# A change to a kernel

A Trainium2 kernel in raw Bass. Each change is traced through the code before it is run; then its result is given, and at the end why.

## The inputs

From the reference program:

~~~python
kernel_name = 'mk_gnn_resnorm_d2_gnn_r8_0d7f06'
~~~

The reference program's inputs, by name, type and shape:

~~~text
x: float32 [12500, 128]
src: int32 [212500]
dst: int32 [212500]
edge_attr_128: float32 [212500, 128]
L0_gnn_WQ: float32 [128, 128]
L0_gnn_WK: float32 [128, 128]
L0_gnn_WV: float32 [128, 128]
L0_gnn_WE: float32 [128, 128]
L0_gnn_bn_gamma: float32 [128]
L0_gnn_bn_beta: float32 [128]
L1_gnn_W: float32 [128, 128]
L1_gnn_att_src: float32 [128]
L1_gnn_att_dst: float32 [128]
L1_gnn_bias_gat: float32 [128]
L1_gnn_W1: float32 [128, 128]
L1_gnn_b1: float32 [128]
L1_gnn_g1: float32 [128]
L1_gnn_be1: float32 [128]
L1_gnn_W2: float32 [128, 128]
L1_gnn_b2: float32 [128]
L1_gnn_g2: float32 [128]
L1_gnn_be2: float32 [128]
~~~

## The kernel

This version passes the check below. Parts that the changes do not touch are left out, as marked.

~~~python
from contextlib import ExitStack
import concourse.bass as bass
from concourse import mybir
F32 = mybir.dt.float32
I32 = mybir.dt.int32
ALU = mybir.AluOpType
ACT = mybir.ActivationFunctionType
AX = mybir.AxisListType.X
P = 128
D = 128
H = 8
DH = D // H
N = 12500
E = 212500
G = 512
NG = -(-N // G)
NP = NG * G
T = G // P
CE = 512
K = CE // P
U, V = 4, 8
# ... lines 22 to 34 left out
LEAD = 2
# ... lines 36 to 43 left out
class Steps:
    def __init__(self, eng, sem, start=0):
        self.eng, self.sem, self.start, self.n = eng, sem, start, 0
    def ordered(self, ins):
        self.n += 1
        ins.then_inc(self.sem, 1)
        self.eng.wait_ge(self.sem, self.start + self.n)
def alone(eng, passed):
    eng.sem_inc(passed, 1)
def lead(eng, sems, by):
    for sem in sems:
        eng.sem_inc(sem, by)
def counted(nc, ctx, m, name):
    m["used"].append(ctx.enter_context(nc.semaphore(name)))
    return m["used"][-1]
def over_groups(eng, body):
    with eng.Fori(0, NG // 2) as turn:
# ... lines 61 to 66 stand in the diff
            body(turn * slots + u, u, False)
    for u in range(slots):
        body(last - slots + u, u, True)
def over_far_windows(eng, m, body):
    most = eng.value_load(m["base_row"][FAR_ROW:FAR_ROW + 1, NC:NC + 1], min_val=0, max_val=N - 1)
    with eng.If(most >= W):
        with eng.register() as visit:
            eng.reg_mov(visit, 0)
            def windows(c):
                reach = eng.value_load(m["base_row"][FAR_ROW:FAR_ROW + 1, bass.ds(c, 1)], min_val=0, max_val=N - 1)
                with eng.If(reach >= W):
                    with eng.Fori(1, reach // W + 1) as j:
                        eng.reg_add(visit, visit, 1)
                        body(c, j, eng.snap(visit, min_val=1, max_val=NC * SHIFTS))
            with eng.Fori(0, NC - 1) as c:
                windows(c)
            windows(NC - 1)
def window_base(nc, eng, m, c, j):
    base = eng.value_load(m["base_row"][0:1, bass.ds(c, 1)], min_val=0, max_val=N - 1)
    return nc.s_assert_within(base + j * W, 0, N - 1, skip_runtime_bounds_check_because="j*64 is at most the chunk's "
                              "largest destination less base[c]")
def at(i, n):
    return bass.ds(i * n, n)
# ... lines 90 to 96 left out
def build(nc, x, src, dst_rows, dst_cols, edges, weights, vectors, out):
    with ExitStack() as ctx:
        def sb(name, shape, dt=F32):
            return ctx.enter_context(nc.sbuf_tensor(name, shape, dt))
# ... lines 101 to 114 left out
        m["acc"] = sb("acc", [P, 3, NP])
# ... lines 116 to 119 left out
        m["ident"] = sb("ident", [P, P])
# ... lines 121 to 123 left out
        m["passed"] = ctx.enter_context(nc.semaphore("passed"))
        m["power"] = sb("power", [P, T])
# ... lines 126 to 133 left out
def prologue(nc, m, dst_rows, dst_cols, weights, vectors):
    with ExitStack() as ctx:
# ... lines 136 to 140 left out
        rows = m["acc"][0:CR, 0, 0:CJ * CE].rearrange("p (j e) -> p j e", e=CE)
        low = m["acc"][0:CR, 1, 0:CJ * CE].rearrange("p (j e) -> p j e", e=CE)
        rows_i = m["acc"][0:CR, 2, 0:CJ * CE].bitcast(I32).rearrange("p (j e) -> p j e", e=CE)
        cols_i = m["acc"][:, 0, CJ * CE:CJ * CE + NC * K].bitcast(I32).rearrange("p (c k) -> p c k", k=K)
# ... lines 145 to 170 left out
        def _(pool):
            nc.gpsimd.memset(m["ident"][:], 0.0).then_inc(ident_zero, 1)
            pool.wait_ge(ident_zero, 1)
            nc.gpsimd.affine_select(out=m["ident"][:], in_=m["ident"][:], compare_op=ALU.not_equal, fill=1.0,
# ... lines 175 to 182 left out
        def _(dve):
            do = Steps(dve, step).ordered
# ... lines 185 to 203 left out
def project(nc, m, x):
    with ExitStack() as ctx:
        sem = lambda name: counted(nc, ctx, m, name)
        sb = lambda name, shape, dt=F32: ctx.enter_context(nc.sbuf_tensor(name, shape, dt))
        ps = lambda name, shape: ctx.enter_context(nc.psum_tensor(name, shape, F32))
        x_in = [sem(f"x_in{s}") for s in range(2)]
        stored = [sem(f"qkv_stored{s}") for s in range(2)]
        turned, copied, kept = sem("x_turned"), sem("xt_copied"), sem("xt_kept")
        projected, q_out, kv_out = sem("projected"), sem("q_out"), sem("kv_out")
        xn = sb("xn", [P, 2, T, D])
        xt = sb("xt", [P, 2, G])
        q = sb("q", [P, 2, T, D])
        kv = sb("kv", [P, 2, T, 2 * D])
        ps_xt = ps("ps_xt", [P, 2, G])
        ps_qkv = ps("ps_qkv", [P, T, G])
        xg = x.rearrange("(g k p) d -> g p k d", k=T, p=P)
        qg = m["q_table"].rearrange("(g k p) d -> g p k d", k=T, p=P)
        kvg = m["kv_table"].rearrange("(g k p) d -> g p k d", k=T, p=P)
        wqkv = m["w"][:, WQ:WV + 1, :].rearrange("p a d -> p (a d)")
        block = ctx.enter_context(nc.Block())
        @block.sync
        def _(sp):
            lead(sp, [*stored], DMA_LEAD)
            for s in range(2):
                sp.dma_start(xn[:, s], xg[s]).then_inc(x_in[s], 16)
            def body(g, s, ahead):
# ... lines 230 to 238 stand in the diff
                body(turn * 2 + 1, 1, True)
            for g in range(NG - 3, NG):
                body(g, g % 2, g + 2 < NG)
            sp.wait_ge(stored[0], 32 * (NG // 2 + 1) + DMA_LEAD)
            sp.wait_ge(stored[1], 32 * (NG // 2) + DMA_LEAD)
# ... lines 244 to 282 stand in the diff
        sem = lambda name: counted(nc, ctx, m, name)
        sb = lambda name, shape, dt=F32: ctx.enter_context(nc.sbuf_tensor(name, shape, dt))
        ps = lambda name, shape: ctx.enter_context(nc.psum_tensor(name, shape, F32))
        src_in = [sem(f"src_in{u}") for u in range(U)]
        edge_in = [sem(f"edge_in{u}") for u in range(U)]
        kv_in = [sem(f"kv_in{u}") for u in range(U)]
        hot_ready, turned, copied = sem("hot_ready"), sem("edges_turned"), sem("edges_copied")
# ... lines 290 to 295 left out
        kv = sb("kv_g", [P, U, K, 2 * D])
# ... lines 297 to 302 left out
        ps_eat = ps("ps_eat", [P, CE])
        ps_hott = ps("ps_hott", [P, CE])
        ps_eh = ps("ps_eh", [P, 2, K, D])
        ps_q = ps("ps_q", [P, 2, K, D])
        ps_sum = ps("ps_sum", [P, 2, CE])
# ... lines 308 to 311 left out
        acc = m["acc"]
        @block.sync
        def _(sp):
            def load_src(c, u):
                sp.dma_start(idx[:, u], row(src_c, c)).then_inc(src_in[u], 16)
            def load_edges(c, u, last=False):
                if last:
# ... lines 319 to 330 left out
            def body(c, u, peeled):
                sp.wait_ge(turned, c + 1)
                load_edges(c + U, u, peeled and c + U == NC - 1)
                sp.wait_ge(spread, c + 1 + LEAD)
                load_window(c + U, u)
                sp.wait_ge(kv_in[u], landed(c, u, 16 * K, U))
                load_src(c + U, u)
            over_chunks(sp, body, NC - U, U)
        @block.gpsimd
        def _(pool):
            def gather(c, u):
                pool.wait_ge(src_in[u], landed(c, u, 16, U))
                alone(pool, m["passed"])
                for k in range(K):
                    nc.gpsimd.indirect_dma_start(
                        out=kv[:, u, k], out_offset=None, in_=m["kv_table"],
# ... lines 347 to 349 left out
            def body(c, u, peeled):
                pool.wait_ge(summed, c + 1 + LEAD)
                gather(c + U, u)
            over_chunks(pool, body, NC - U, U)
        @block.tensor
        def _(pe):
            lead(pe, [spread, summed], LEAD)
            def turn(c, u):
                pe.wait_ge(edge_in[u], landed(c, u, 32, U))
                pe.wait_ge(hot_ready, c + 1)
                pe.wait_ge(copied, c + LEAD)
                for k in range(K):
                    nc.tensor.transpose(ps_eat[:, at(k, P)], ea[:, u, k], m["ident"][:])
                for k in range(K):
                    mm = nc.tensor.transpose(ps_hott[0:W, at(k, P)], hot[:, u, k], m["ident"][:])
                mm.then_inc(turned, 1)
            def spread_out(c, u, first=False):
                b = u % 2
                pe.wait_ge(copied, c + 1 + LEAD)
                if not first:
                    pe.wait_ge(gated, c - 1 + LEAD)
                for k in range(K):
                    nc.tensor.matmul(ps_q[:, b, k], hott[:, b, at(k, P)], qw[:, u], start=True, stop=True)
                for k in range(K):
                    mm = nc.tensor.matmul(ps_eh[:, b, k], eat[:, b, at(k, P)], m["w"][:, WE], start=True, stop=True)
                mm.then_inc(spread, 1)
            def sum_up(c, u):
                b = u % 2
                pe.wait_ge(valued, c + 1)
                for k in range(K):
                    nc.tensor.matmul(ps_sum[:, b, 0:W], kv[:, u, k, D:2 * D], hot[:, u, k], start=(k == 0), stop=(k == K - 1))
                for k in range(K):
                    mm = nc.tensor.matmul(ps_sum[:, b, W:2 * W], pex[:, b, k], hot[:, u, k],
                                          start=(k == 0), stop=(k == K - 1))
                mm.then_inc(summed, 1)
            turn(0, 0)
            turn(1, 1)
            spread_out(0, 0, True)
            def body(c, u, peeled):
                if not (peeled and c + 2 >= NC):
                    turn(c + 2, (u + 2) % U)
                if not (peeled and c + 1 >= NC):
                    spread_out(c + 1, (u + 1) % U)
                sum_up(c, u)
            over_chunks(pe, body, NC, U)
        @block.scalar
        def _(act):
            lead(act, [copied], LEAD)
            def copy_out(c, u, first=False):
                b = u % 2
                act.wait_ge(turned, c + 1)
                if not first:
                    act.wait_ge(spread, c - 1 + LEAD)
                nc.scalar.copy(eat[:, b], ps_eat[:])
                nc.scalar.copy(hott[:, b], ps_hott[0:W, :]).then_inc(copied, 1)
            def weigh(c, u, first=False):
# ... lines 406 to 409 left out
                nc.scalar.activation(pex[:, b].rearrange("p k (h d) -> p (k h) d", d=DH),
                                     score[:, b].unsqueeze(2).to_broadcast([P, K * H, DH]), ACT.Exp).then_inc(weighed, 1)
# ... lines 412 to 414 left out
            def body(c, u, peeled):
                if not (peeled and c + 2 >= NC):
                    copy_out(c + 2, (u + 2) % U)
                if not (peeled and c + 1 >= NC):
                    weigh(c + 1, (u + 1) % U)
            over_chunks(act, body, NC, U)
        @block.vector
        def _(dve):
# ... lines 423 to 429 left out
            def attend(c, u):
# ... lines 431 to 434 left out
                nc.vector.tensor_tensor(prod[:].rearrange("p (k d) -> p k d", d=D), ps_q[:, b],
                                        kv[:, u, :, 0:D], ALU.mult).then_inc(mult, 1)
# ... lines 437 to 456 left out
            nc.vector.memset(acc[:, 0], 0.0).then_inc(clear, 1)
            nc.vector.memset(acc[:, 1], ATTN_EPS).then_inc(clear, 1)
# ... lines 459 to 464 left out
            def body(c, u, peeled):
                if not (peeled and c + 3 >= NC):
                    one_hot(c + 3, (u + 3) % U)
                if not (peeled and c + 1 >= NC):
                    attend(c + 1, (u + 1) % U)
                add_up(c, u)
                if not (peeled and c + 1 >= NC):
                    value(c + 1, (u + 1) % U)
            over_chunks(dve, body, NC, U)
def far_windows0(nc, m, src, edges):
    with ExitStack() as ctx:
        sem = lambda name: counted(nc, ctx, m, name)
        sb = lambda name, shape, dt=F32: ctx.enter_context(nc.sbuf_tensor(name, shape, dt))
        ps = lambda name, shape: ctx.enter_context(nc.psum_tensor(name, shape, F32))
        cleared = sem("far0_cleared")
        src_in, edge_in, kv_in = sem("far0_src_in"), sem("far0_edge_in"), sem("far0_kv_in")
        hot_ready, turned, copied = sem("far0_hot_ready"), sem("far0_turned"), sem("far0_copied")
# ... lines 482 to 486 left out
        kv = sb("far0_kv", [P, K, 2 * D])
# ... lines 488 to 491 left out
        ps_eat, ps_hott = ps("far0_ps_eat", [P, CE]), ps("far0_ps_hott", [P, CE])
        ps_eh, ps_q, ps_sum = ps("far0_ps_eh", [P, K, D]), ps("far0_ps_q", [P, K, D]), ps("far0_ps_sum", [P, CE])
# ... lines 494 to 498 left out
        def _(sp):
            sp.wait_ge(cleared, 1)
            def body(c, j, visit):
                sp.dma_start(idx[:], row(src_c, c)).then_inc(src_in, 16)
                base = window_base(nc, sp, m, c, j)
                sp.dma_start(qw[:], m["q_table"][bass.ds(base, W), :]).then_inc(edge_in, 16)
                if isinstance(c, int):
                    sp.dma_start(ea[0:LAST // K].rearrange("p k d -> p (k d)"), ea_last).then_inc(edge_in, 16)
                else:
                    sp.dma_start(ea[:].rearrange("p k d -> p (k d)"), row(ea_c, c)).then_inc(edge_in, 16)
                sp.wait_ge(added, visit)
            over_far_windows(sp, m, body)
        @block.gpsimd
        def _(pool):
            def body(c, j, visit):
                pool.wait_ge(src_in, visit * 16)
                alone(pool, m["passed"])
                for k in range(K):
                    nc.gpsimd.indirect_dma_start(
                        out=kv[:, k], out_offset=None, in_=m["kv_table"],
                        in_offset=bass.IndirectOffsetOnAxis(ap=idx[:, k:k + 1], axis=0)).then_inc(kv_in, 16)
            over_far_windows(pool, m, body)
        @block.tensor
        def _(pe):
            def body(c, j, visit):
                pe.wait_ge(edge_in, visit * 32)
                pe.wait_ge(hot_ready, visit)
                for k in range(K):
                    nc.tensor.transpose(ps_eat[:, at(k, P)], ea[:, k], m["ident"][:])
                for k in range(K):
                    mm = nc.tensor.transpose(ps_hott[0:W, at(k, P)], hot[:, k], m["ident"][:])
                mm.then_inc(turned, 1)
                pe.wait_ge(copied, visit)
                alone(pe, m["passed"])
                for k in range(K):
                    nc.tensor.matmul(ps_q[:, k], hott[:, at(k, P)], qw[:], start=True, stop=True)
                for k in range(K):
                    mm = nc.tensor.matmul(ps_eh[:, k], eat[:, at(k, P)], m["w"][:, WE], start=True, stop=True)
                mm.then_inc(spread, 1)
                pe.wait_ge(valued, visit)
                alone(pe, m["passed"])
                for k in range(K):
                    nc.tensor.matmul(ps_sum[:, 0:W], kv[:, k, D:2 * D], hot[:, k], start=(k == 0), stop=(k == K - 1))
                for k in range(K):
                    mm = nc.tensor.matmul(ps_sum[:, W:2 * W], pex[:, k], hot[:, k], start=(k == 0), stop=(k == K - 1))
                mm.then_inc(summed, 1)
            over_far_windows(pe, m, body)
        @block.scalar
        def _(act):
            def body(c, j, visit):
                act.wait_ge(turned, visit)
                nc.scalar.copy(eat[:], ps_eat[:])
                nc.scalar.copy(hott[:], ps_hott[0:W, :]).then_inc(copied, 1)
                act.wait_ge(scored, visit)
                nc.scalar.activation(pex[:].rearrange("p k (h d) -> p (k h) d", d=DH),
                                     score[:].unsqueeze(2).to_broadcast([P, K * H, DH]), ACT.Exp).then_inc(weighed, 1)
            over_far_windows(act, m, body)
        @block.vector
        def _(dve):
            nc.vector.memset(ea[:], 0.0).then_inc(cleared, 1)
            dve.sem_inc(step, 4)
            def body(c, j, visit):
                do = Steps(dve, step, visit * 4).ordered
# ... lines 562 to 569 left out
                do(nc.vector.tensor_tensor(prod[:], ps_q[:], kv[:, :, 0:D], ALU.mult))
                do(nc.vector.tensor_tensor(prod[:], prod[:], ps_eh[:], ALU.mult))
                do(nc.vector.tensor_reduce(score[:], prod[:].rearrange("p k (h d) -> p (k h) d", d=DH), AX, ALU.add))
                nc.vector.tensor_scalar(score[:], score[:], CLIP, -CLIP, ALU.min, ALU.max).then_inc(scored, 1)
                dve.wait_ge(weighed, visit)
                values = kv[:, :, D:2 * D]
                nc.vector.tensor_tensor(values, values, pex[:], ALU.mult).then_inc(valued, 1)
                base = window_base(nc, dve, m, c, j)
                window = m["acc"][:, 0:2, bass.ds(base, W)]
# ... lines 579 to 583 left out
def batch_norm_scale(nc, do, mv, rstd, scale, shift, gamma, beta):
    do(nc.vector.tensor_tensor(scale, rstd, gamma, ALU.mult))
    do(nc.vector.tensor_tensor(shift, mv[:, 0:1], scale, ALU.mult))
    return nc.vector.tensor_tensor(shift, beta, shift, ALU.subtract)
def moments(nc, do, hold, y, stats, mv):
    for k in range(T):
        last = nc.vector.bn_stats(stats[:, k], y[:, k])
    do(last)
    hold()
    for k in range(T):
        last = nc.vector.bn_aggr(mv[:, k], stats[:, k])
    do(last)
    return nc.vector.tensor_scalar(mv[:, :, 1], mv[:, :, 1], NORM_EPS, None, ALU.add)
def one_over_deviation(nc, out, var, power):
    return nc.gpsimd.tensor_tensor(out, var, power, ALU.pow)
def nodes0(nc, m):
    with ExitStack() as ctx:
        sem = lambda name: counted(nc, ctx, m, name)
        sb = lambda name, shape, dt=F32: ctx.enter_context(nc.sbuf_tensor(name, shape, dt))
        ps = lambda name, shape: ctx.enter_context(nc.psum_tensor(name, shape, F32))
        wt_turned, wt_copied, wa_made, wa_ready = sem("wt_turned"), sem("wt_copied"), sem("wa_made"), sem("wa_ready")
        h_step, scale_ready, ones_set = sem("h_step"), sem("scale_ready"), sem("ones_set")
        bn_var, bn_dev, ln_var, ln_dev = sem("bn_var"), sem("bn_dev"), sem("ln_var"), sem("ln_dev")
        den_out, den_in, inverted, inv_out = sem("den_out"), sem("den_in"), sem("inverted"), sem("inv_out")
        inv_in = [sem(f"inv_in{piece}") for piece in range(len(PIECES))]
        hn_ready, y_ready, y_turned = sem("hn_ready"), sem("y_ready"), sem("y_turned")
        ln_step, ln_ready, x1_ready = sem("ln_step"), sem("ln_ready"), sem("x1_ready")
        x1_turned, x1t_ready, multiplied = sem("x1_turned"), sem("x1t_ready"), sem("multiplied")
        row_ready, logit_read = sem("row_ready"), sem("logit_read")
        taken, kept = sem("taken"), sem("max_kept")
        x1t_out = [sem(f"x1t_out{s}") for s in range(2)]
        row_out = [sem(f"row_out{s}") for s in range(2)]
        acc, vec, w = m["acc"], m["vec"], m["w"]
        stats = sb("bn_slices", [P, NG, 6])
        mv, scale, shift = sb("bn_mv", [P, 2]), sb("bn_scale", [P, 1]), sb("bn_shift", [P, 1])
# ... lines 619 to 623 left out
        hn = sb("hn", [P, 2, G])
        y = sb("y", [P, 2, G])
        lst, lmv = sb("lst", [P, T, 6]), sb("lmv", [P, T, 2])
        lsc, lsh, lrs = sb("lsc", [P, 2, T]), sb("lsh", [P, 2, T]), sb("lrs", [P, T])
        x1 = sb("x1", [P, T, D])
        x1t = sb("x1t", [P, 2, G])
# ... lines 630 to 636 stand in the diff
        ps_logit = ps("ps_logit", [P, G])
        ps_ad = ps("ps_ad", [P, G])
        table = m["xl_table"].rearrange("(g k p) d -> g p k d", k=T, p=P)
        block = ctx.enter_context(nc.Block())
        den = sb("den0", [P, H * NP // P])
        def inverse_back(eng, heads):
            for piece, (first, end) in enumerate(PIECES):
                for h in heads:
                    eng.dma_start(acc[h * DH:(h + 1) * DH, 1, first * G:end * G],
                                  m["inv_rows"][h, first * G:end * G].partition_broadcast(DH)).then_inc(inv_in[piece], 16)
        @block.sync
        def _(sp):
            sp.dma_start(m["den_rows"], acc[0:P:DH, 1, :]).then_inc(den_out, 16)
# ... lines 650 to 656 left out
            def body(g, s):
                sp.wait_ge(x1t_ready, g + 1)
                sp.dma_start(m["x1t_table"][:, at(g, G)], x1t[:, s]).then_inc(x1t_out[s], 16)
                sp.wait_ge(row_ready, g + 1 + LEAD)
                sp.dma_start(row(table, g), xl[:, s]).then_inc(row_out[s], 16)
                sp.dma_start(m["ad_row"][at(g, G)].unsqueeze(0), ad[:, s]).then_inc(row_out[s], 16)
            over_groups(sp, body)
# ... lines 664 to 667 left out
        def _(pool):
# ... lines 669 to 671 left out
            nc.gpsimd.memset(acc[:, 1], 1.0).then_inc(ones_set, 1)
            with pool.Fori(0, NG) as g:
                pool.wait_ge(ln_var, g + 1)
                one_over_deviation(nc, lrs[:], lmv[:, :, 1], m["power"][:]).then_inc(ln_dev, 1)
            pool.wait_ge(ones_set, 1)
        @block.tensor
        def _(pe):
            lead(pe, [x1_turned], LEAD)
            nc.tensor.transpose(ps_x1t[:, 0:D], w[:, W1G], m["ident"][:]).then_inc(wt_turned, 1)
            pe.wait_ge(wt_copied, 1)
            nc.tensor.matmul(ps_ad[:, 0:2], w1gt[:], vec[:, ASRC:ADST + 1], start=True, stop=True).then_inc(wa_made, 1)
# ... lines 683 to 690 stand in the diff
                for k in range(T):
                    mm = nc.tensor.transpose(ps_x1t[:, at(k, P)], x1[:, k], m["ident"][:])
                mm.then_inc(x1_turned, 1)
            def multiply(g, s):
                pe.wait_ge(x1t_ready, g + 1)
                pe.wait_ge(row_ready, g + LEAD)
                pe.wait_ge(taken, 2 * g + LEAD)
                nc.tensor.matmul(ps_xlt[:], w[:, W1G], x1t[:, s], start=True, stop=True)
                nc.tensor.matmul(ps_logit[:], wa_both[:], x1t[:, s], start=True, stop=True)
                nc.tensor.matmul(ps_ad[0:1, :], wa[:, 1:2], x1t[:, s], start=True, stop=True)
# ... lines 701 to 716 stand in the diff
            act.wait_ge(inv_out, 16)
            inverse_back(act, range(1, H, 2))
            act.wait_ge(wt_turned, 1)
# ... lines 720 to 732 stand in the diff
                act.wait_ge(x1_turned, g + 1 + LEAD)
                act.wait_ge(x1t_out[s], before(g, s, 16, 2) + DMA_LEAD)
                nc.scalar.copy(x1t[:, s], ps_x1t[:]).then_inc(x1t_ready, 1)
            def rows_out(g, s):
                act.wait_ge(multiplied, g + 1)
# ... lines 738 to 759 stand in the diff
            dve.wait_ge(den_in, 16)
            nc.vector.reciprocal(den[:], den[:]).then_inc(inverted, 1)
            for piece, (first, end) in enumerate(PIECES):
                dve.wait_ge(inv_in[piece], 16 * H)
                with dve.Fori(first, end) as g:
                    do = Steps(dve, h_step, g * 3).ordered
                    part = acc[:, 0, at(g, G)]
                    do(nc.vector.tensor_tensor(part, part, acc[:, 1, at(g, G)], ALU.mult))
                    do(nc.vector.tensor_tensor(part, part, acc[:, 2, at(g, G)], ALU.add))
                    do(nc.vector.bn_stats(stats[:, bass.ds(g, 1)].rearrange("p a s -> p (a s)"), acc[:, 0, at(g, SG)]))
            do = Steps(dve, h_step, NG * 3).ordered
# ... lines 771 to 773 left out
            batch_norm_scale(nc, do, mv[:], dev[:], scale[:], shift[:],
# ... lines 775 to 778 left out
            do(nc.vector.tensor_copy(waug[:, 0:D], w[:, W1G]))
            do(nc.vector.tensor_copy(waug[:, D:D + 1], wa[:, 0:1]))
            do(nc.vector.tensor_tensor(wa_both[:], wa[:, 0:1].to_broadcast([P, P]), wa[:, 1:2].to_broadcast([P, P]), ALU.add))
            nc.vector.tensor_copy(logit[:, 0:1], wa[:, 0:1]).then_inc(wa_ready, 1)
# ... lines 783 to 791 stand in the diff
                nc.vector.scalar_tensor_tensor(lsh[:, s], lmv[:, :, 0], -1.0, lrs[:], ALU.mult,
                                               ALU.mult).then_inc(ln_ready, 1)
            def take(g):
                dve.wait_ge(multiplied, g + 1)
                dve.wait_ge(hn_ready, g + 1)
                dve.wait_ge(kept, g + LEAD)
                nc.vector.tensor_copy(acc[:, 0, at(g, G)], ps_xlt[:]).then_inc(taken, 1)
# ... lines 799 to 822 stand in the diff
        sem = lambda name: ctx.enter_context(nc.semaphore(name))
        sb = lambda name, shape, dt=F32: ctx.enter_context(nc.sbuf_tensor(name, shape, dt))
        ps = lambda name, shape: ctx.enter_context(nc.psum_tensor(name, shape, F32))
        src_in = [sem(f"src1_in{u}") for u in range(V)]
        ad_in = [sem(f"ad_in{u}") for u in range(V)]
        xl_in = [sem(f"xl_in{u}") for u in range(V)]
        summed_logit, leaky, off_ready, masked = sem("summed_logit"), sem("leaky"), sem("off_ready"), sem("masked")
        largest, turned, column = sem("largest"), sem("max_turned"), sem("max_column")
# ... lines 831 to 846 left out
        ps_top = ps("ps_top", [P, 2, G])
        ps_max = ps("ps_max", [P, 2, G])
        ps_sum = ps("ps_sum1", [P, 2, CE])
        src_c = src.rearrange("(c p k) -> c p k", p=P, k=K)
        block = ctx.enter_context(nc.Block())
        acc = m["acc"]
# ... lines 853 to 863 left out
            def body(c, u, peeled):
                sp.wait_ge(largest, c + 1)
                load_window(c + V, u)
                sp.wait_ge(xl_in[u], landed(c, u, 16 * K, V))
                load_src(c + V, u)
# ... lines 869 to 872 left out
        def _(pool):
            def gather(c, u):
                pool.wait_ge(src_in[u], landed(c, u, 16, V))
                alone(pool, m["passed"])
# ... lines 877 to 882 left out
            def body(c, u, peeled):
                pool.wait_ge(summed, c + 1 + LEAD)
                gather(c + V, u)
            over_chunks(pool, body, NC - V, V)
        @block.tensor
        def _(pe):
            lead(pe, [summed], LEAD)
            def turn_top(c, u):
                pe.wait_ge(largest, c + 1)
                alone(pe, m["passed"])
                nc.tensor.transpose(ps_top[0:W, u % 2, 0:P], top[:, u % 2], m["ident"][:]).then_inc(turned, 1)
            def spread_max(c, u):
                pe.wait_ge(column, c + 1)
                nc.tensor.matmul(ps_max[:, u % 2, 0:W], col[:, u % 2:u % 2 + 1].to_broadcast([W, P]),
                                 m["ident"][0:W, 0:W], start=True, stop=True).then_inc(spread, 1)
# ... lines 898 to 908 left out
            def body(c, u, peeled):
                if not (peeled and c + 3 >= NC):
                    spread_max(c + 3, (u + 3) % V)
                if not (peeled and c + 4 >= NC):
                    turn_top(c + 4, (u + 4) % V)
                if not (peeled and c + 1 >= NC):
                    sum_up(c + 1, (u + 1) % V)
            over_chunks(pe, body, NC, V)
        @block.scalar
        def _(act):
            lead(act, [weighed], LEAD)
            def weigh(c, u, first=False):
# ... lines 921 to 925 left out
                nc.scalar.copy(acc[:, 2, bass.ds(base, W)], newm[:, b]).then_inc(max_written, 1)
                nc.scalar.activation(fade[:, u % 4], drop[:, b], ACT.Exp)
                nc.scalar.activation(pw[:, b], lg[:, u % 4], ACT.Exp).then_inc(weighed, 1)
            def logits(c, u, first=False):
# ... lines 930 to 933 left out
                for k in range(K):
                    last = nc.scalar.activation(lg[:, u % 4, k], adw[:, u], ACT.Identity, bias=xg[:, u, k, D:D + 1])
                last.then_inc(summed_logit, 1)
# ... lines 937 to 941 left out
            def body(c, u, peeled):
                if not (peeled and c + 2 >= NC):
                    weigh(c + 2, (u + 2) % V)
                if not (peeled and c + 5 >= NC):
                    logits(c + 5, (u + 5) % V)
            over_chunks(act, body, NC, V)
        @block.vector
        def _(dve):
# ... lines 950 to 968 left out
            def max_column(c, u):
                b = u % 2
                dve.wait_ge(turned, c + 1)
# ... lines 972 to 981 left out
            def shift(c, u, running):
# ... lines 983 to 1016 left out
            def body(c, u, peeled):
                done = lambda ahead: peeled and c + ahead >= NC
                if not done(3):
                    max_column(c + 3, (u + 3) % V)
                if not done(4):
                    find_off(c + 4, (u + 4) % V)
                if not done(2):
                    running = new_max(c + 2, (u + 2) % V)
                if not done(4):
                    mask(c + 4, (u + 4) % V)
                if not done(2):
                    shift(c + 2, (u + 2) % V, running)
                window = rescale(c, u)
                if not done(4):
                    find_top(c + 4, (u + 4) % V)
                add_up(c, u, window)
                if not done(1):
                    sum_slots(c + 1, (u + 1) % V)
                dve.wait_ge(added, c + 1)
            over_chunks(dve, body, NC, V)
def far_windows1(nc, m, src):
    with ExitStack() as ctx:
        sem = lambda name: ctx.enter_context(nc.semaphore(name))
        sb = lambda name, shape, dt=F32: ctx.enter_context(nc.sbuf_tensor(name, shape, dt))
        ps = lambda name, shape: ctx.enter_context(nc.psum_tensor(name, shape, F32))
        ones_set = sem("far1_ones_set")
        src_in, ad_in, xl_in = sem("far1_src_in"), sem("far1_ad_in"), sem("far1_xl_in")
        summed_logit, largest, turned = sem("far1_summed_logit"), sem("far1_largest"), sem("far1_turned")
# ... lines 1045 to 1056 left out
        acc = m["acc"]
# ... lines 1058 to 1060 left out
            def body(c, j, visit):
                sp.dma_start(idx[:], row(src_c, c)).then_inc(src_in, 16)
                base = window_base(nc, sp, m, c, j)
                sp.dma_start(adw[:], m["ad_row"][bass.ds(base, W)].partition_broadcast(P)).then_inc(ad_in, 16)
                sp.wait_ge(added, visit)
# ... lines 1066 to 1068 left out
            def body(c, j, visit):
                pool.wait_ge(src_in, visit * 16)
                alone(pool, m["passed"])
                for k in range(K):
                    nc.gpsimd.indirect_dma_start(
                        out=xg[:, k], out_offset=None, in_=m["xl_table"],
                        in_offset=bass.IndirectOffsetOnAxis(ap=idx[:, k:k + 1], axis=0)).then_inc(xl_in, 16)
            over_far_windows(pool, m, body)
        @block.tensor
        def _(pe):
            pe.wait_ge(ones_set, 1)
            def body(c, j, visit):
                pe.wait_ge(largest, visit)
                alone(pe, m["passed"])
                nc.tensor.transpose(ps_top[0:W, 0:P], top[:], m["ident"][:]).then_inc(turned, 1)
                pe.wait_ge(column, visit)
                nc.tensor.matmul(ps_max[:, 0:W], col[:].to_broadcast([W, P]), m["ident"][0:W, 0:W],
                                 start=True, stop=True).then_inc(spread, 1)
                pe.wait_ge(weighed, visit)
                for k in range(K):
                    nc.tensor.matmul(ps_sum[:, 0:W], xg[:, k, 0:D], pw[:, k], start=(k == 0), stop=(k == K - 1))
                for k in range(K):
                    mm = nc.tensor.matmul(ps_sum[:, W:2 * W], ones[:], pw[:, k], start=(k == 0), stop=(k == K - 1))
                mm.then_inc(summed, 1)
            over_far_windows(pe, m, body)
        @block.scalar
        def _(act):
            def body(c, j, visit):
                act.wait_ge(ad_in, visit * 16)
                act.wait_ge(xl_in, visit * (16 * K))
                for k in range(K):
                    last = nc.scalar.activation(lg[:, k], adw[:], ACT.Identity, bias=xg[:, k, D:D + 1])
                last.then_inc(summed_logit, 1)
                base = window_base(nc, act, m, c, j)
                act.wait_ge(shifted, visit)
                nc.scalar.activation(fade[:], drop[:], ACT.Exp)
                nc.scalar.copy(acc[:, 2, bass.ds(base, W)], newm[:])
                nc.scalar.activation(pw[:], lg[:], ACT.Exp).then_inc(weighed, 1)
            over_far_windows(act, m, body)
        @block.vector
        def _(dve):
            nc.vector.memset(ones[:], 1.0).then_inc(ones_set, 1)
            dve.sem_inc(step, 6)
            def body(c, j, visit):
# ... lines 1113 to 1122 left out
                dve.wait_ge(turned, visit)
# ... lines 1124 to 1139 left out
def nodes1(nc, m, out):
    with ExitStack() as ctx:
        sem = lambda name: ctx.enter_context(nc.semaphore(name))
        sb = lambda name, shape, dt=F32: ctx.enter_context(nc.sbuf_tensor(name, shape, dt))
        ps = lambda name, shape: ctx.enter_context(nc.psum_tensor(name, shape, F32))
        acc, vec, w = m["acc"], m["vec"], m["w"]
# ... lines 1146 to 1153 left out
        bn_var, bn_dev, ln_var, ln_dev = sem("bn_var1"), sem("bn_dev1"), sem("ln_var1"), sem("ln_dev1")
        x1_in = [sem(f"x1_in{s}") for s in range(2)]
        out_stored = [sem(f"out_stored{s}") for s in range(2)]
        h_ready, y_ready, y_turned = sem("h_ready1"), sem("y_ready1"), sem("y_turned1")
        ln_step, ln_ready, normed = sem("ln_step1"), sem("ln_ready1"), sem("normed1")
# ... lines 1159 to 1165 left out
        scale, shift, dev = sb("scale1", [P, 2]), sb("shift1", [P, 2]), sb("dev1", [P, 2])
        den = sb("den1", [P, NP // P])
        quot = sb("quot", [P, 2, SG])
        lst, lmv = sb("lst1", [P, T, 6]), sb("lmv1", [P, T, 2])
        lsc, lsh, lrs = sb("lsc1", [P, 2, T]), sb("lsh1", [P, 2, T]), sb("lrs1", [P, T])
        ps_lin = ps("ps_lin", [P, 2, 512])
        ps_y = ps("ps_y1", [P, 2, T, D])
# ... lines 1173 to 1175 left out
        def _(sp):
            lead(sp, [*out_stored], DMA_LEAD)
            sp.dma_start(m["den_row1"].unsqueeze(0), acc[0:1, 1, :]).then_inc(den_out, 16)
# ... lines 1179 to 1183 left out
            sp.dma_start(acc[:, 1, :], m["inv_row1"].partition_broadcast(P)).then_inc(inv_in, 16)
            def load(g, s):
                sp.dma_start(x1t[:, s], m["x1t_table"][:, at(g, G)]).then_inc(x1_in[s], 16)
            load(0, 0)
            load(1, 1)
            def body(g, s, ahead=True):
                if ahead:
                    sp.wait_ge(y_ready, g + 1 + LEAD)
                    load(g + 2, s)
                sp.wait_ge(normed, g + 1 + LEAD)
                sp.dma_start(row(out_g, g), xo[:, s]).then_inc(out_stored[s], 16)
# ... lines 1195 to 1202 left out
        def _(pool):
# ... lines 1204 to 1206 left out
            with pool.Fori(0, NG) as g:
                pool.wait_ge(ln_var, g + 1)
                one_over_deviation(nc, lrs[:], lmv[:, :, 1], m["power"][:]).then_inc(ln_dev, 1)
        @block.tensor
        def _(pe):
            lead(pe, [*lin, y_turned], LEAD)
            def linear(layer):
                def body(g, s):
                    pe.wait_ge(*((o_ready, g + 1 + LEAD) if layer == 0 else (relu_ready, g + 1)))
                    pe.wait_ge(lin_out[layer], g + LEAD)
                    nc.tensor.matmul(ps_lin[:, s, 0:SG], w[:, WM1 + layer], (o if layer == 0 else r)[:, s, 0:SG],
                                     start=True, stop=True).then_inc(lin[layer], 1)
# ... lines 1219 to 1221 left out
            def body(g, s):
                pe.wait_ge(y_ready, g + 1 + LEAD)
                pe.wait_ge(normed, g + LEAD)
                for k in range(T):
                    mm = nc.tensor.transpose(ps_y[:, s, k], y[:, s, at(k, P)], m["ident"][:])
                mm.then_inc(y_turned, 1)
            over_groups(pe, body)
        @block.scalar
        def _(act):
            lead(act, [*lin_out, normed, o_ready], LEAD)
            def bias_out(layer, g, s):
                act.wait_ge(lin[layer], g + 1 + LEAD)
                nc.scalar.activation(acc[:, layer, at(g, SG)], ps_lin[:, s, 0:SG], ACT.Identity,
                                     bias=vec[:, B1 + 3 * layer:B1 + 3 * layer + 1]).then_inc(lin_out[layer], 1)
            def with_bias(g, s):
                act.wait_ge(divided, g + 1)
                act.wait_ge(lin[0], g - 1 + LEAD)
                nc.scalar.activation(o[:, s], quot[:, s], ACT.Identity, bias=vec[:, BGAT:BGAT + 1]).then_inc(o_ready, 1)
            act.wait_ge(divided, 1)
            nc.scalar.activation(o[:, 0], quot[:, 0], ACT.Identity, bias=vec[:, BGAT:BGAT + 1]).then_inc(o_ready, 1)
# ... lines 1242 to 1249 left out
            def hidden(g, s):
                act.wait_ge(lin[1], g + LEAD)
                nc.scalar.activation(r[:, s, 0:SG], acc[:, 0, at(g, SG)], ACT.Relu, bias=shift[:, 0:1],
                                     scale=scale[:, 0:1]).then_inc(relu_ready, 1)
# ... lines 1254 to 1256 left out
            def last_relu(g, s):
                act.wait_ge(y_ready, g + LEAD)
                nc.scalar.activation(r[:, s], acc[:, 1, at(g, G)], ACT.Relu, bias=shift[:, 1:2],
                                     scale=scale[:, 1:2]).then_inc(h_ready, 1)
            def normalise(g, s):
                act.wait_ge(ln_ready, g + 1)
                act.wait_ge(out_stored[s], before(g, s, 16, 2) + DMA_LEAD)
                for k in range(T):
                    last = nc.scalar.activation(xo[:, s, k], ps_y[:, s, k], ACT.Identity, bias=lsh[:, s, k:k + 1],
                                                scale=lsc[:, s, k:k + 1])
                last.then_inc(normed, 1)
            last_relu(0, 0)
            def body(g, s):
                last_relu(g + 1, 1 - s)
                normalise(g, s)
# ... lines 1272 to 1276 left out
        def _(dve):
# ... lines 1278 to 1286 left out
            def slice_stats(layer, g):
                dve.wait_ge(lin_out[layer], g + 1 + LEAD)
                nc.vector.bn_stats(stats[:, bass.ds(g, 1)].rearrange("p a s -> p (a s)"),
                                   acc[:, layer, at(g, SG)]).then_inc(stat[layer], 1)
# ... lines 1291 to 1316 left out
            def body(g, s):
                dve.wait_ge(h_ready, g + 1)
                dve.wait_ge(x1_in[s], landed(g, s, 16, 2))
                dve.wait_ge(y_turned, g + LEAD)
                nc.vector.scalar_tensor_tensor(y[:, s], x1t[:, s], 2.0, r[:, s], ALU.mult, ALU.add).then_inc(y_ready, 1)
                dve.wait_ge(y_turned, g + 1 + LEAD)
                do = Steps(dve, ln_step, g * 2).ordered
                moments(nc, do, lambda: alone(dve, m["passed"]), ps_y[:, s], lst, lmv).then_inc(ln_var, 1)
                dve.wait_ge(ln_dev, g + 1)
                nc.vector.tensor_copy(lsc[:, s], lrs[:])
                nc.vector.scalar_tensor_tensor(lsh[:, s], lmv[:, :, 0], -1.0, lrs[:], ALU.mult,
                                               ALU.mult).then_inc(ln_ready, 1)
# ... lines 1329 to 1354 left out
~~~

## The check

Each version is built for the chip and then run in the instruction-level simulator with its race detector on. The run must end, and the outputs must be finite and agree with the reference within bounds. A version can fail by a data race, a semaphore race, a deadlock, NaN or inf, wrong values, a read of memory that it has not written, or a refusal by the build. The simulator fills memory that was never written with NaN and refuses most reads of bytes that still belong to an earlier tile. The race detector takes semaphore waits and drains, with what follows from them, as order. Queue order serves between TensorE's matmuls and transposes, except in the row-tile case below; on another engine it does not order a compute instruction's write after an earlier compute instruction's read, whatever the distance. It also counts as data races, when nothing orders them, two engines on one PSUM bank and 32-partition quadrant, reads included; two matmuls from different row tiles of one tiling mode into one bank and quadrant; and two Pool instructions in which different Q7 cores both read or both write the same 16 partitions, the cores being counted from each operand's start partition. A wait on an engine's compute instruction covers its earlier compute instructions. Most reads of SBUF or PSUM bytes last written under another tensor's name are refused, padding included.

## Change 1, to the kernel above

~~~diff
--- before.py
+++ after.py
@@ -61,6 +61,14 @@
         body(turn * 2, 0)
         body(turn * 2 + 1, 1)
     body(NG - 1, 0)
+def over_groups_ahead(eng, body):
+    with eng.Fori(0, (NG - 5) // 2) as turn:
+        body(turn * 2, 0)
+        body(turn * 2 + 1, 1)
+    for g in range(NG - 5, NG):
+        body(g, g % 2)
+def exists(g):
+    return not isinstance(g, int) or g < NG
 def over_chunks(eng, body, last, slots):
     with eng.Fori(0, last // slots - 1) as turn:
         for u in range(slots):
@@ -230,9 +238,9 @@
                 if ahead:
                     sp.wait_ge(turned, g + 1)
                     sp.dma_start(xn[:, s], row(xg, g + 2)).then_inc(x_in[s], 16)
-                sp.wait_ge(q_out, g + 1 + LEAD)
+                sp.wait_ge(q_out, g * 2 + 2 + LEAD)
                 sp.dma_start(row(qg, g), q[:, s]).then_inc(stored[s], 16)
-                sp.wait_ge(kv_out, g + 1 + LEAD)
+                sp.wait_ge(kv_out, g * 2 + 2 + LEAD)
                 sp.dma_start(row(kvg, g), kv[:, s]).then_inc(stored[s], 16)
             with sp.Fori(0, (NG - 3) // 2) as turn:
                 body(turn * 2, 0, True)
@@ -244,39 +252,55 @@
         @block.tensor
         def _(pe):
             lead(pe, [projected], LEAD)
-            def body(g, s):
+            def turn_x(g, s):
                 pe.wait_ge(x_in[s], landed(g, s, 16, 2))
-                pe.wait_ge(kept, g + LEAD)
+                if not (isinstance(g, int) and g < 2):
+                    pe.wait_ge(kept, g - 1 + LEAD)
                 for k in range(T):
                     mm = nc.tensor.transpose(ps_xt[:, s, at(k, P)], xn[:, s, k], m["ident"][:])
                 mm.then_inc(turned, 1)
+            turn_x(0, 0)
+            def body(g, s):
+                if exists(g + 1):
+                    turn_x(g + 1, 1 - s)
                 pe.wait_ge(copied, g + 1)
-                pe.wait_ge(kv_out, g + LEAD)
-                pe.wait_ge(q_out, g + LEAD)
-                for k in range(T):
-                    mm = nc.tensor.matmul(ps_qkv[:, k, 0:3 * D], xt[:, s, at(k, P)], wqkv, start=True, stop=True)
-                mm.then_inc(projected, 1)
-            over_groups(pe, body)
+                for half in range(2):
+                    pe.wait_ge(kv_out, g * 2 + half + LEAD - 1)
+                    pe.wait_ge(q_out, g * 2 + half + LEAD - 1)
+                    for k in (2 * half, 2 * half + 1):
+                        mm = nc.tensor.matmul(ps_qkv[:, k, 0:3 * D], xt[:, s, at(k, P)], wqkv, start=True, stop=True)
+                    mm.then_inc(projected, 1)
+            over_groups_ahead(pe, body)
         @block.scalar
         def _(act):
             lead(act, [q_out], LEAD)
+            def copy_x(g, s):
+                act.wait_ge(turned, g + 1)
+                if not (isinstance(g, int) and g < 2):
+                    act.wait_ge(projected, g * 2 - 2 + LEAD)
+                nc.scalar.activation(xt[:, s], ps_xt[:, s], ACT.Identity).then_inc(copied, 1)
+            copy_x(0, 0)
             def body(g, s):
-                act.wait_ge(turned, g + 1)
-                act.wait_ge(projected, g + LEAD)
-                nc.scalar.copy(xt[:, s], ps_xt[:, s]).then_inc(copied, 1)
-                act.wait_ge(projected, g + 1 + LEAD)
+                if exists(g + 1):
+                    copy_x(g + 1, 1 - s)
                 act.wait_ge(stored[s], before(g, s, 32, 2) + DMA_LEAD)
-                nc.scalar.mul(q[:, s], ps_qkv[:, :, 0:D], DH ** -0.5).then_inc(q_out, 1)
-            over_groups(act, body)
+                for half in range(2):
+                    tiles = slice(2 * half, 2 * half + 2)
+                    act.wait_ge(projected, g * 2 + half + 1 + LEAD)
+                    nc.scalar.activation(q[:, s, tiles], ps_qkv[:, tiles, 0:D], ACT.Identity,
+                                         scale=DH ** -0.5).then_inc(q_out, 1)
+            over_groups_ahead(act, body)
         @block.vector
         def _(dve):
             lead(dve, [kept, kv_out], LEAD)
             def body(g, s):
                 dve.wait_ge(copied, g + 1)
                 nc.vector.tensor_copy(m["acc"][:, 2, at(g, G)], ps_xt[:, s]).then_inc(kept, 1)
-                dve.wait_ge(q_out, g + 1 + LEAD)
                 dve.wait_ge(stored[s], before(g, s, 32, 2) + DMA_LEAD)
-                nc.vector.tensor_copy(kv[:, s], ps_qkv[:, :, D:3 * D]).then_inc(kv_out, 1)
+                for half in range(2):
+                    tiles = slice(2 * half, 2 * half + 2)
+                    dve.wait_ge(q_out, g * 2 + half + 1 + LEAD)
+                    nc.vector.tensor_copy(kv[:, s, tiles], ps_qkv[:, tiles, D:3 * D]).then_inc(kv_out, 1)
             over_groups(dve, body)
 def edges0(nc, m, src, edges):
     with ExitStack() as ctx:
@@ -630,7 +654,7 @@
         xl = sb("xl", [P, 2, T, ROW1])
         ad = sb("ad", [1, 2, G])
         logit = sb("logit", [P, G])
-        ps_y = ps("ps_y", [P, T, D])
+        ps_y = ps("ps_y", [P, 2, T, D])
         ps_x1t = ps("ps_x1t", [P, G])
         ps_xl = ps("ps_xl", [P, T, 2 * D])
         ps_xlt = ps("ps_xlt", [P, G])
@@ -683,8 +707,10 @@
             pe.wait_ge(wa_ready, 1)
             def turn_y(g, s):
                 pe.wait_ge(y_ready, g + 1 + LEAD)
+                if not (isinstance(g, int) and g < 2):
+                    pe.wait_ge(x1_ready, g - 1)
                 for k in range(T):
-                    mm = nc.tensor.transpose(ps_y[:, k], y[:, s, at(k, P)], m["ident"][:])
+                    mm = nc.tensor.transpose(ps_y[:, s, k], y[:, s, at(k, P)], m["ident"][:])
                 mm.then_inc(y_turned, 1)
             def turn_x1(g):
                 pe.wait_ge(x1_ready, g + 1)
@@ -701,16 +727,16 @@
                 for k in range(T):
                     mm = nc.tensor.matmul(ps_xl[:, k, 0:ROW1], x1t[:, s, at(k, P)], waug[:], start=True, stop=True)
                 mm.then_inc(multiplied, 1)
-            turn_y(0, 0)
-            def body(g, s, last=False):
-                turn_x1(g)
-                if not last:
-                    turn_y(g + 1, 1 - s)
+            for g in range(3):
+                turn_y(g, g % 2)
+            turn_x1(0)
+            def body(g, s):
                 multiply(g, s)
-            with pe.Fori(0, NG // 2) as turn:
-                body(turn * 2, 0)
-                body(turn * 2 + 1, 1)
-            body(NG - 1, 0, True)
+                if exists(g + 3):
+                    turn_y(g + 3, 1 - s)
+                if exists(g + 1):
+                    turn_x1(g + 1)
+            over_groups_ahead(pe, body)
         @block.scalar
         def _(act):
             lead(act, [row_ready], LEAD)
@@ -720,13 +746,14 @@
             nc.scalar.copy(w1gt[:], ps_x1t[:, 0:D]).then_inc(wt_copied, 1)
             act.wait_ge(scale_ready, 1)
             def batch_norm(g, s):
-                act.wait_ge(y_ready, g - 1 + LEAD)
+                if not (isinstance(g, int) and g < 2):
+                    act.wait_ge(y_ready, g - 1 + LEAD)
                 nc.scalar.activation(hn[:, s], acc[:, 0, at(g, G)], ACT.Identity, bias=shift[:], scale=scale[:]).then_inc(hn_ready, 1)
             def layer_norm(g, s):
                 act.wait_ge(ln_ready, g + 1)
                 act.wait_ge(x1_turned, g + LEAD)
                 for k in range(T):
-                    last = nc.scalar.activation(x1[:, k], ps_y[:, k], ACT.Identity, bias=lsh[:, s, k:k + 1],
+                    last = nc.scalar.activation(x1[:, k], ps_y[:, s, k], ACT.Identity, bias=lsh[:, s, k:k + 1],
                                                 scale=lsc[:, s, k:k + 1])
                 last.then_inc(x1_ready, 1)
             def keep_x1t(g, s):
@@ -738,22 +765,17 @@
                 act.wait_ge(row_out[s], before(g, s, 32, 2) + DMA_LEAD)
                 nc.scalar.copy(xl[:, s], ps_xl[:, :, 0:ROW1])
                 nc.scalar.copy(ad[:, s], ps_ad[0:1, :]).then_inc(row_ready, 1)
-            nc.scalar.activation(hn[:, 0], acc[:, 0, 0:G], ACT.Identity, bias=shift[:], scale=scale[:]).then_inc(hn_ready, 1)
-            batch_norm(1, 1)
+            for g in range(4):
+                batch_norm(g, g % 2)
             layer_norm(0, 0)
-            def body(g, s, last=False, last_but_one=False):
+            def body(g, s):
                 keep_x1t(g, s)
-                if not (last or last_but_one):
-                    batch_norm(g + 2, s)
+                if exists(g + 1):
+                    layer_norm(g + 1, 1 - s)
+                if exists(g + 4):
+                    batch_norm(g + 4, s)
                 rows_out(g, s)
-                if not last:
-                    layer_norm(g + 1, 1 - s)
-            with act.Fori(0, (NG - 3) // 2) as turn:
-                body(turn * 2, 0)
-                body(turn * 2 + 1, 1)
-            body(NG - 3, 0)
-            body(NG - 2, 1, last_but_one=True)
-            body(NG - 1, 0, last=True)
+            over_groups_ahead(act, body)
         @block.vector
         def _(dve):
             lead(dve, [taken, y_ready, kept], LEAD)
@@ -783,9 +805,9 @@
             def add_x(g, s):
                 dve.wait_ge(hn_ready, g + 1)
                 nc.vector.tensor_tensor(y[:, s], hn[:, s], acc[:, 2, at(g, G)], ALU.add).then_inc(y_ready, 1)
-            def node_moments(g):
+            def node_moments(g, s):
                 dve.wait_ge(y_turned, g + 1)
-                moments(nc, Steps(dve, ln_step, g * 2).ordered, lambda: alone(dve, m["passed"]), ps_y, lst, lmv).then_inc(ln_var, 1)
+                moments(nc, Steps(dve, ln_step, g * 2).ordered, lambda: alone(dve, m["passed"]), ps_y[:, s], lst, lmv).then_inc(ln_var, 1)
             def statistics(g, s):
                 dve.wait_ge(ln_dev, g + 1)
                 nc.vector.tensor_copy(lsc[:, s], lrs[:])
@@ -799,24 +821,20 @@
                 nc.vector.tensor_copy(logit[:], ps_logit[:]).then_inc(taken, 1)
                 dve.wait_ge(taken, 2 * g + 2 + LEAD)
                 nc.vector.scalar_tensor_tensor(acc[:, 2, at(g, G)], logit[:], SLOPE, logit[:], ALU.mult, ALU.max).then_inc(kept, 1)
-            add_x(0, 0)
-            add_x(1, 1)
-            node_moments(0)
+            for g in range(3):
+                add_x(g, g % 2)
+            node_moments(0, 0)
             statistics(0, 0)
-            def body(g, s, last=False, last_but_one=False):
-                if not (last or last_but_one):
-                    add_x(g + 2, s)
-                if not last:
-                    node_moments(g + 1)
+            node_moments(1, 1)
+            def body(g, s):
+                if exists(g + 1):
+                    statistics(g + 1, 1 - s)
+                if exists(g + 3):
+                    add_x(g + 3, 1 - s)
+                if exists(g + 2):
+                    node_moments(g + 2, s)
                 take(g)
-                if not last:
-                    statistics(g + 1, 1 - s)
-            with dve.Fori(0, (NG - 3) // 2) as turn:
-                body(turn * 2, 0)
-                body(turn * 2 + 1, 1)
-            body(NG - 3, 0)
-            body(NG - 2, 1, last_but_one=True)
-            body(NG - 1, 0, last=True)
+            over_groups_ahead(dve, body)
             dve.wait_ge(kept, NG + LEAD)
 def edges1(nc, m, src):
     with ExitStack() as ctx:
~~~

### Trace

**Step 1. The hunks.**
- Helpers: adds `over_groups_ahead` (a Fori over `(NG - 5) // 2` turns, then five Python groups) and `exists`.
- project, SP: the `q_out` and `kv_out` waits become `g * 2 + 2 + LEAD`.
- project, PE: `turn_x` runs one group ahead into `ps_xt[:, s]`; the projection is split in halves over `ps_qkv` banks 0,1 and 2,3; `projected` counts two per group.
- project, ACT: `copy_x` runs one ahead into `xt[:, s]`; `q` is written in halves; copy and mul become activations.
- project, DVE: `kv` in halves; the `stored` wait moves ahead of the `q_out` wait.
- nodes0, PSUM: `ps_y` becomes `[P, 2, T, D]`.
- nodes0, PE: `turn_y` goes to slot s with an `x1_ready` wait, three ahead; `turn_x1` one ahead.
- nodes0, ACT: `batch_norm` four ahead, `layer_norm` moved before it.
- nodes0, DVE: `add_x` three ahead, moments two ahead, statistics one ahead. Buffers: `y`, `hn`, `lsc`, `lsh`, `lmv`, `acc`.

**Step 2. Loop bounds.** NG = 25 and NP = 12800. The Fori has 10 turns, so g runs 0..19 and the tail covers 20..24 with `g % 2` starting at 0. The furthest look-ahead inside the Fori is 19 + 4 = 23, below 25. In the tail, `exists(24)` holds at g = 20 for +4, and at g = 21 it is false. ACT then makes 4 + 21 = 25 batch norms. DVE makes 3 + 22 adds and 2 + 23 moments. Counts agree.

**Step 3. project, ps_xt.** Can `turn_x(h)` overwrite a bank still being read? It waits for `kept` at h - 1 + LEAD, so h - 1 real increments, groups 0..h-2. DVE's kept copy follows `copied`, so ACT's read is covered too. At h = 2 this is one real increment, group 0; at h = 24, 23 of them. At h = 1 in the Fori the value is 2, which the lead meets. The two slots are separate 2 KiB banks.

**Step 4. project, ps_qkv.** For group g half 0, the wait is `g * 2 + LEAD - 1`, so 2g - 1 real, which is group g-1's first half. Half 1 needs 2g, its second half. Both `q_out` and `kv_out` are waited on. DVE reads a half only after ACT's `q_out` for that half, so the engines do not meet in a bank; ACT on banks 2,3 beside DVE on 0,1 is allowed. The Trainium skill's PSUM page makes a collision a matter of one bank and one quadrant.

**Step 5. project, xt, q, kv.** `copy_x(h)` waits for 2h - 2 real projections, which completes group h-2, the last reader of `xt[:, s]`. Both ACT and DVE wait on `stored[s]` for all earlier stores before writing. The earlier position of DVE's wait matters little: new stores on that slot need `q_out`, itself after ACT's own full wait, so no later increment can stand in for an earlier one. SP waits for both halves before each store. Identity with a default bias has the same form as the existing Exp call. An AP of two tiles by 128 columns is legal.

**Step 6. project, deadlock.** PE body(g) needs x for g+1. SP issues that in body(g-1), ahead of its `q_out` wait, after only `turned` g and the outputs of g-2. ACT's `copy_x(g+1)` needs projection g-1, already issued by PE. The chain always goes back.

**Step 7. nodes0, PSUM space.** Banks: `ps_y` 2, `ps_x1t` 1, `ps_xl` 2, `ps_xlt` 1, `ps_logit` 1, `ps_ad` 1. That is 8 of 8, so it fits.

**Step 8. nodes0, ps_y and ps_x1t.** `turn_y(2, 0)` waits `x1_ready` at 1; layer norm 0 has then read `ps_y[:, 0]`, and DVE's moments 0 precede it through `ln_ready`. A middle trip, h = 13, needs 12, groups 0..11, and group 11 used that slot. `turn_x1(g + 1)` follows `multiply(g)`, which waited `x1t_ready` g+1, so ACT has read `ps_x1t`.

**Step 9. nodes0, hn and x1.** `batch_norm(2, 0)` waits `y_ready` at 1 + LEAD: add 0 has read `hn[:, 0]`. `batch_norm(g + 4)` needs g+3 adds, covering group g+2 of that slot. `layer_norm(g + 1)` waits for `x1_turned` g+1 real, so x1 is free.

**Step 10. nodes0, y.** The buffer stays `y = sb("y", [P, 2, G])`, two slots, but DVE now begins with

`for g in range(3): add_x(g, g % 2)`

Trips: g = 0 writes `y[:, 0]`, g = 1 writes `y[:, 1]`, g = 2 writes `y[:, 0]` again. The reader of the first value is PE's `turn_y(0, 0)`, four transposes of `y[:, 0, at(k, P)]`, ending in `y_turned` 1. What orders add 2 after them? `add_x` contains only `dve.wait_ge(hn_ready, g + 1)`, here 3. That increment is `batch_norm(2, 0)`, which waited `y_ready` at 3, meaning DVE's own add 0. The earlier batch norms follow `scale_ready`. No PE completion of `turn_y(0)` enters this chain. The first DVE wait on `y_turned` is in `node_moments(0, 0)`, after all three adds.

The old order issued adds 0 and 1, then `node_moments(0)` with `y_turned` 1, and only then add 2. The move removed that cover.

**Step 11. Is the same true in the steady loop?** Body(g) calls `add_x(g + 3, 1 - s)`, whose slot last held g+1. `node_moments(g + 1)` ran in the previous body, or at g = 0 as `node_moments(1, 1)`, and waited `y_turned` g+2. Ordered for g = 0, 10 and 21. Only the prologue's third add is bare.

**Step 12. Remaining places.** `statistics(g + 1)` rewrites `lsc[:, 1 - s]` last read by layer norm g-1; `y_turned` g+2 implies `x1_ready` g through `turn_y(g + 1)`. `lmv` is rewritten only after the waited step in `moments`, which covers the earlier statistics. `take(g)` writes `acc[:, 0]` after `hn_ready` g+1 and `acc[:, 2]` after a wait on `taken` that covers add g. The waits of nodes0 form no cycle: moments g+2 need `turn_y(g + 2)` in PE body(g-1), which rests on take g-2 and layer norm g.

**Step 13. Weighing.** The project half traces clean, and nodes0 has one hole: DVE's write of group 2 into `y[:, 0]` and PE's read of group 0 from it have no semaphore path. The missing order is there on every schedule, so the race detector should report it whatever the timing. Values might also turn wrong, but the unordered pair is met first. The forecast is a data race on `y` in SBUF.

Verdict before the run: it fails with a data race (chance of passing: 4 in 100).

### Result

The version failed with a data race.

~~~text
RaceCondition: Single-core race (core 0)
WRITE(y) without proper synchronization with prior op READ(y) which is PE instruction #10187, but this WRITE is only synchronized with PE instructions through #10186.
Prior Instruction I-2518 :  PE Matmult wait:S[y_ready]>=3 out=[dt.float32@ps_y_set:[[1024, 128], [1, 128]]] in=[dt.float32@ident_set:[[128, 128], [1, 128]], dt.float32@y_set:[[1024, 128], [1, 128]]] start_tensor_calc=True stop_tensor_calc=True is_transpose=True tile_size=(128, 128) tile_position=(0, 0) 
Current Instruction I-3041 : DVE TensorTensor wait:S[hn_ready]>=3 out=[dt.float32@y_set:[[1024, 128], [1, 512]]] in=[dt.float32@hn_set:[[1024, 128], [1, 512]], dt.float32@acc_set+26624:[[38400, 128], [1, 512]]] op=AluOpType.add  update:S[y_ready]++1
~~~

## Trying a fix

Step 10 found this fault: DVE I-3041, waiting `hn_ready` 3, is `add_x(2, 0)`; its WRITE of `y[:, 0]` is covered only through PE #10186, while #10187, I-2518 of `turn_y(0, 0)`, may still be reading. Moving it behind `node_moments(0, 0)` supplies `y_turned` 1.

~~~diff
--- before.py
+++ after.py
@@ -822,7 +822,8 @@
                 dve.wait_ge(taken, 2 * g + 2 + LEAD)
                 nc.vector.scalar_tensor_tensor(acc[:, 2, at(g, G)], logit[:], SLOPE, logit[:], ALU.mult, ALU.max).then_inc(kept, 1)
-            for g in range(3):
+            for g in range(2):
                 add_x(g, g % 2)
             node_moments(0, 0)
+            add_x(2, 0)
             statistics(0, 0)
             node_moments(1, 1)
~~~

`node_moments(0, 0)` waits for `y_turned` 1, set by the last transpose of `turn_y(0, 0)`, so the third add follows every read of group 0. The add count stays 25. No cycle arises: `turn_y(0, 0)` needs only add 0, and `batch_norm(3, 1)` only adds 0 and 1. The steady loop already has this order. What remains is a fault in nodes0 that the early stop hid. Chance of passing: 90 in 100.

The patched version passed the check.

The pass confirms that waiting for `y_turned` 1 before the third add is enough; the patched version was not run on a chip. The check found no further fault in nodes0 behind the early stop. The patch cures the fault and keeps the look-ahead of the steady loops. It gives up only the freedom of add 2 to start before `node_moments(0, 0)`. A wait for `y_turned` 1 placed directly before that add would also serve.

## Why change 1 failed

A buffer slot that another engine reads may be rewritten only when the new write is ordered after that read's completion. The check takes semaphore waits and drains, with what follows from them, as that order; the Trainium skill's overview calls unsynchronised concurrent access to the same memory a real hazard. Before the change, `node_moments(0)` stood ahead of add 2. On a chip a late transpose could read group 2's values; how often is not run.

The trace in hindsight. The forecast of the first run was right, and by the cause that the message names. Step 10 decided it: it walked the three prologue adds by slot and asked what orders the third.

The numbers of step 2 hold on recount: 25 groups, 10 turns, 22 looped adds and 23 looped moments. So do the 8 PSUM banks of step 7. Step 11's "Only the prologue's third add is bare" also stands: `add_x(g + 3, 1 - s)` follows a wait for `y_turned` g + 2.

The patched version leaves the project half, the `ps_y` slots and the steady loops as they were, so its pass supports the closures of steps 3 to 9, 11 and 12 under the checker.

To carry over. When a software pipeline is made to run further ahead while a buffer keeps its number of slots, check that each prologue write that reuses a slot is ordered after the reader's completion, by a wait of its own or through earlier waits. A steady loop that is ordered does not cover a prologue that issues the same steps in another order.
